# A change to a kernel

A Trainium2 kernel in raw Bass. Each change is traced through the code before it is run; then its result is given, and at the end why.

## The inputs

From the reference program:

~~~python
kernel_name = 'mk_recurrent_d1_jaxref_r8_0e30f8'
~~~

The reference program's inputs, by name, type and shape:

~~~text
L0_attn_x: float32 [4, 512, 256]
L0_attn_Wq: float32 [256, 128]
L0_attn_Wk: float32 [256, 128]
L0_attn_Wkg1: float32 [256, 16]
L0_attn_Wkg2: float32 [16, 128]
L0_attn_bkg2: float32 [128]
L0_attn_Wv: float32 [256, 256]
L0_attn_Wg: float32 [256, 256]
L0_attn_bg: float32 [256]
L0_attn_Wo: float32 [256, 256]
L0_attn_ln1_w: float32 [256]
L0_attn_ln2_w: float32 [256]
L0_attn_W1: float32 [256, 704]
L0_attn_W3: float32 [256, 704]
L0_attn_W2: float32 [704, 256]
L0_ffn_router_w: float32 [16, 256]
L0_ffn_expert_bias: float32 [16]
L0_ffn_gate_proj: float32 [16, 256, 224]
L0_ffn_up_proj: float32 [16, 256, 224]
L0_ffn_down_proj: float32 [16, 224, 256]
~~~

## The kernel

This version passes the check below. Parts that the changes do not touch are left out, as marked.

~~~python
from contextlib import ExitStack
import concourse.bass as bass
from concourse import mybir
F32 = mybir.dt.float32
F32R = mybir.dt.float32r
F16 = mybir.dt.float16
I32 = mybir.dt.int32
U32 = mybir.dt.uint32
ALU = mybir.AluOpType
ACT = mybir.ActivationFunctionType
AX = mybir.AxisListType
P = 128
EPS = 1e-5
RSQRT_MAGIC = 0x5F3759DF
NEG_HALF_MAGIC = RSQRT_MAGIC - 0x400000 + 0x40000000
NEWTON = 3
def sem_chain(eng, sem, base, per=0, it=0, between=None):
    count = [base]
    def step(ins):
        if ins is None:
            return count[0]
        count[0] += 1
        ins.then_inc(sem, 1)
        if between:
            between()
        eng.wait_ge(sem, it * per + count[0])
        return count[0]
    return step
def build_block(nc, x, Wq, Wk, Wkg1, Wkg2, bkg2, Wv, Wg, bg, Wo, ln1_w, ln2_w, W1, W3, W2,
                router_w, expert_bias, gate_proj, up_proj, down_proj, out):
    B, L, D = x.shape
    T = B * L
    NT = T // P
    TPB = L // P
    KC = D // P
    E, _, I = gate_proj.shape
    F = W1.shape[1]
    QK = Wq.shape[1]
    R = Wkg1.shape[1]
    H = 16
    KD = QK // H
    HD = D // H
    DH = HD // KC
    KS = float(HD) ** -0.5
    NORMALIZER = 16.0
    TOP = 4
    SLOT_TILES = -(-(T * TOP // P + E - 1) // 4) * 4
    SLOTS = SLOT_TILES * P
    ROW = D + 2 + E
    SCALE_C, TOKEN_C, WEIGHT_C = D, D + 1, D + 2
    HK = I // 2
    IC = 2
    assert QK == P and D == 2 * P and B * H * KD * HD == 4 * P * HD and L == 512
    QC, KCOL, ZC, VC, GC = 0, QK, 2 * QK, 3 * QK, 3 * QK + D
    WA = 3 * QK + 2 * D
    FT = [(c * P, min(P, F - c * P)) for c in range((F + P - 1) // P)]
    NF = len(FT)
    FULL = F // P * P
    REST = F - FULL
    assert 2 * REST == P
    HP = [slice(0, P)] * (NF - 1) + [slice(REST, P)]
    xr = x.rearrange("b l d -> (b l) d").rearrange("(t p) d -> p t d", p=P)
    outr = out.rearrange("b l d -> (b l) d").rearrange("(t p) d -> p t d", p=P)
    v_dram = nc.dram_tensor("v_scratch", (B, HD, H, L), F32, kind="Internal").ap()
    rows_dram = nc.dram_tensor("rows_scratch", (SLOTS, ROW), F32, kind="Internal").ap()
    y_dram = [nc.dram_tensor(f"y_scratch{i}", (T + P, D), F32, kind="Internal").ap() for i in range(2)]
    with ExitStack() as ctx:
        def sem(name):
            return ctx.enter_context(nc.semaphore(name))
        def sb(name, shape, dt, scope=ctx):
            return scope.enter_context(nc.sbuf_tensor(name, shape, dt))
        xn = sb("xn", [P, NT, D], F32)
        ident = sb("ident", [P, P], F32)
        ident16 = sb("ident16", [P, P], F16)
# ... lines 75 to 97 left out
        att = ExitStack()
# ... lines 99 to 107 left out
        vt = sb("vt", [P, 2, L], F32, pre1)
        pre1.close()
        vrep = sb("vrep", [P, 2, 2, L], F32, att)
        kv = sb("kv", [P, 2, 2, L], F32, att)
        st = sb("st", [P, 2, 2, L], F32, att)
        qs = sb("qs", [P, 2, 2, L], F32, att)
        zrow_f = sb("zrow", [P, 2 * P + 32], F32, att)
        zrow = zrow_f[:, 0:ROW]
        sb("fill1", [P, KC * 2 * I - 2 * P - 32], F32, att)
        g_sb = sb("g_sb", [P, KC, T], F32, att)
        wo = sb("wo", [P, KC, D], F32, att)
        w13 = sb("w13", [P, 2, KC, 2 * F], F16, att)
        w2 = sb("w2", [P, NF, D], F32, att)
# ... lines 121 to 132 left out
        def rsb(name, shape=(P, NT, E), dt=F32):
            return sb(name, list(shape), dt, rt)
# ... lines 135 to 144 left out
        sm = rsb("sm", (P, NT))
        wgt = rsb("wgt")
# ... lines 147 to 164 left out
        rows = sb("rows", [P, NT, ROW], F32, att)
# ... lines 166 to 175 left out
        grow = [sb(f"grow{i}", [P, TPB], F32, att) for i in range(4)]
        att.close()
        UN = 16
        w_gu_f = sb("w_gu", [P, E + 1, KC * 2 * I], F32)
        w_gu = w_gu_f[:, :, :].bitcast(F16).rearrange("p e (a c n) -> p e a c n", a=2, c=KC)
        gu_raw = w_gu_f[:, :, :].rearrange("p e (c n) -> p e c n", c=KC)
        X = sb("X", [P, UN, ROW], F32)
        X16 = X[:, :, :].bitcast(F16)
        sb("fill2", [P, KC * T + KC * D - UN * ROW], F32)
        xT = sb("xT", [P, 2, 2, KC, P], F16)
        y = sb("y", [P, UN, D], F32)
        sl = sb("sl", [P, 2, I], F32)
        h = sb("h", [P, 2, I], F32)
        hT = sb("hT", [HK, 2, IC, P], F32)
        xback_f = sb("xback", [P, NT, D], F32)
        wd = sb("wd", [HK, E, IC, D], F32)
        sum_f = w_gu_f[:, :, :].rearrange("p e n -> p (e n)")
        turn_ps = ctx.enter_context(nc.psum_tensor("turn_ps", [P, 2, 512], F32))
        mm_ps = ctx.enter_context(nc.psum_tensor("mm_ps", [P, 4, 512], F32))
        sum_ps = ctx.enter_context(nc.psum_tensor("sum_ps", [P, 2, 512], F32))
        PS = T0, T1 = [turn_ps[:, i, :] for i in range(2)]
        M = [mm_ps[:, i, :] for i in range(4)]
        O0, O1 = [sum_ps[:, i, :] for i in range(2)]
        K_BANK, A_BANK = M[3], O1
        NBANK = 3
        s = {n: sem(n) for n in """
            const_pool const_dve x_in0 x_in1 x_in2 x_in3 wa_in wz_in small_in stats rsq_seed rsq_done1 rsq_seed2
            rsq_done2 xn_ready anh_ready anl_ready wk1_t wk1_copied wz_ready rw_t wprep_act wprep_dve w13_in
            wo_in w2_in zero_fill tp_ready tp_evac proj_ready evac_act evac_dve zb_ready zln_ready zls_ready
            a_ready logits_ready dve_chain pool_chain act_chain exp_ready m16_ready cum_ready route_ready ex_in
            scatter zero_row ln1k_ready cscale wv_mean wv_ready dve_max vt_ready vt_out0 vt_out1 prep_done lg_ready vr_in0 vr_in1
            k_bank a_bank kv_ready st_ready qs_ready gla_used oT_evac pool_turn act_turn tpo_ready sq_ready
            head_dve on_ready tpb_ready gs_ready og_ready wo_ready xb_ready ms_ready
            row_dve row_rstd an2_ready tpn_ready an2hi_ready an2lo_ready gu_ready sg_ready hf_ready w2_ready xc_ready y_zero ew_ready ewh_ready wd_in xt_ready xe_ready eg_ready sl_ready
            hm_ready ht_ready he_ready dn_ready ye_ready y_out0 y_out1 y_slots act_turn3 xr_in ysum_ready
            silu_ready tile_chain tiles_named fin_mul out_ready out_done""".split()}
        y_out = [s["y_out0"], s["y_out1"]]
        x_in = [sem(f"row_in{i}") for i in range(UN)]
        raw_in = [sem(f"raw_in{i}") for i in range(E // 2)]
        vr_in = [s["vr_in0"], s["vr_in1"]]
        vt_out = [s["vt_out0"], s["vt_out1"]]
        def rsqrt_seed(step, r, v, magic=RSQRT_MAGIC):
            step(nc.vector.tensor_scalar(r.bitcast(I32), v.bitcast(I32), 1, None, ALU.logical_shift_right))
            nc_i = nc.vector.tensor_scalar(r.bitcast(I32), r.bitcast(I32), -1.0, float(magic), ALU.mult, ALU.add)
            return nc_i
        def rsqrt_newton(eng, step, r, v, t):
            for n in range(NEWTON):
                step(eng.tensor_tensor(t, r, r, ALU.mult))
                step(eng.tensor_tensor(t, t, v, ALU.mult))
                step(eng.tensor_scalar(t, t, -0.5, 1.5, ALU.mult, ALU.add))
                ins = eng.tensor_tensor(r, r, t, ALU.mult)
                if n < NEWTON - 1:
                    step(ins)
            return ins
        def rsqrt_newton_neg(step, r, neg_half_v, t):
            for n in range(NEWTON):
                step(nc.vector.tensor_tensor(t, r, r, ALU.mult))
                step(nc.vector.tensor_tensor(t, t, neg_half_v, ALU.mult))
                ins = nc.vector.scalar_tensor_tensor(out=r, in0=t, scalar=1.5, in1=r, op0=ALU.add, op1=ALU.mult)
                if n < NEWTON - 1:
                    step(ins)
            return ins
        xq = [s[f"x_in{c}"] for c in range(B)]
        NSMALL = 2 + 1 + KC + 1
        NWPREP = 4 * KC + KC + 1
        WK1p = T0[0:R, 0:KC * P].rearrange("p (c n) -> p c n", c=KC)
        RWp = T1[:, 0:KC * E].rearrange("p (c n) -> p c n", c=KC)
        Zp = M[0][:, 0:KC * QK].rearrange("p (c n) -> p c n", c=KC)
        def hk_view(ap, from_hk):
            return ap.rearrange("p (h k) -> p k h", k=KD) if from_hk else ap.rearrange("p (k h) -> p k h", k=KD)
        def wparts(c, part):
            w = lambda col: w_a[:, part, c, col:col + QK]
            for col, scale in ((QC, ln1[:, c:c + 1]), (KCOL, ln1k[:, c:c + 1])):
                yield hk_view(w(col), False), hk_view(wa_raw[:, c, col:col + QK], True), scale
            for col in (VC, GC):
                yield (w_a[:, part, c, col:col + D].rearrange("p (d h) -> p d h", d=HD),
                       wa_raw[:, c, col:col + D].rearrange("p (h d) -> p d h", d=HD), ln1[:, c:c + 1])
        def triple(pe, out_ap, pairs):
            for n, (lhsT, rhs) in enumerate(pairs):
                last = nc.tensor.matmul(out_ap, lhsT, rhs, start=(n == 0), stop=(n == len(pairs) - 1))
            return last
        U = HD // 2
        TOK = lambda b: bass.ds(b * L, L)
        TILES = lambda b, i=0, n=TPB: bass.ds(b * TPB + i, n)
        pair_bc = lambda ap: ap.rearrange("p (a l) -> p a l", a=1).to_broadcast((P, 2, L))
        def wait(eng, sem_, value):
            if not isinstance(value, int) or value > 0:
                eng.wait_ge(sem_, value)
        def turns(eng, step_fn):
            batch = lambda i: i if 0 <= i < B else None
            for it in range(B + 2):
                for u in range(U):
                    step_fn(batch(it), batch(it - 1), batch(it - 2), u)
        head4 = lambda ap: ap.rearrange("p (t h) -> p t h", t=TPB)
        def attention_over(eng):
            eng.wait_ge(s["xc_ready"], 2 * B + 2)
        GROUPS = SLOT_TILES // UN
        def expert(eng, t):
            return eng.value_load(tile_expert[0:1, bass.ds(t, 1)], min_val=0, max_val=E - 1)
        PIECES = NT // 2
        TPP = NT // PIECES
# ... lines 277 to 279 left out
        def experts_at(c, u):
            if not isinstance(c, int):
                return ()
            e = (c - B + 2) * U + u - 1
            return (E - 2, E - 1) if e == E - 2 else (e,) if e >= 0 else ()
        block = ctx.enter_context(nc.Block())
        @block.sync
        def _(sp):
# ... lines 288 to 306 left out
            def store_values(b):
                for c in range(2):
                    sp.wait_ge(s["vt_ready"], b * 2 + (c + 1))
                    sp.dma_start(v_dram[bass.ds(b, 1), c * DH:(c + 1) * DH].rearrange("b d h l -> (b d h) l"),
                                 vt[:, c, :]).then_inc(vt_out[c], 16)
            def load_values(b, u):
                for j in range(2):
                    src = v_dram[bass.ds(b, 1), 2 * u + j].rearrange("b h l -> (b h) l")
                    sp.dma_start(vrep[:, u % 2, j, :], bass.AP(tensor=src.tensor, offset=src.offset,
                                                               ap=[[0, KD], [L, H], [1, L]])).then_inc(vr_in[u % 2], 16)
            with sp.Fori(0, B - 1) as b:
                store_values(b)
# ... lines 319 to 333 left out
            sp.wait_ge(s["zero_fill"], 16 * NT)
            sp.wait_ge(s["y_zero"], 16 * U)
            def load_gate_up(e):
                for i, w in enumerate((gate_proj, up_proj)):
                    sp.dma_start(gu_raw[:, e + 1, :, i * I:(i + 1) * I],
                                 w[e].rearrange("(c p) n -> p c n", p=P)).then_inc(raw_in[e // 2], 16)
            for e in range(E):
                load_gate_up(e)
            def load_down(e0, e1):
                sp.dma_start(wd[:, e0:e1, :, :].rearrange("p e i d -> p (e i) d"),
                             down_proj[e0:e1].rearrange("e (i p) d -> p (e i) d", p=HK)).then_inc(s["wd_in"], 16)
            def load_rows(g, u):
                sp.dma_start(X[:, u, :], rows_dram[bass.ds((g * UN + u) * P, P), :]).then_inc(x_in[u], 16)
            sp.wait_ge(s["tpn_ready"], KC * B)
            sp.wait_ge(s["scatter"], 16 * NT * TOP)
            for u in range(UN):
                load_rows(0, u)
            load_down(0, E - 2)
            sp.wait_ge(s["gu_ready"], 2 * NF * B)
            load_down(E - 2, E)
            attention_over(sp)
            sp.dma_start(xback_f[:, :, :], xr).then_inc(s["xr_in"], 16)
            with sp.Fori(1, GROUPS) as g:
                for u in range(UN):
                    sp.wait_ge(s["y_slots"], g * UN + (u + 3))
                    load_rows(g, u)
            for i in range(2):
                sp.wait_ge(y_out[i], 16 * SLOT_TILES // 2)
            sp.wait_ge(s["eg_ready"], SLOT_TILES + 2)
            for c in range(PIECES):
                for i, dst in enumerate((ysum, ysum2)):
                    sp.dma_start(dst[c].rearrange("p (t d) -> p t d", t=TPP),
                                 y_dram[i].rearrange("(t p) d -> p t d", p=P)[:, c * TPP:(c + 1) * TPP, :])\
                        .then_inc(x_in[c], 16)
            for c in range(PIECES):
                sp.wait_ge(s["out_ready"], c + 1)
                sp.dma_start(outr[:, c * TPP:(c + 1) * TPP, :], ysum[c].rearrange("p (t d) -> p t d", t=TPP))\
                    .then_inc(s["out_done"], 16)
            sp.wait_ge(s["out_done"], 16 * PIECES)
        @block.gpsimd
        def _(pool):
            step = sem_chain(pool, s["pool_chain"], 0)
            step(nc.gpsimd.memset(zrow[:, :], 0.0))
            nc.gpsimd.iota(zrow[:, TOKEN_C:TOKEN_C + 1].bitcast(U32), pattern=[[0, 1]], base=T,
                           channel_multiplier=1).then_inc(s["zero_row"], 1)
            step(nc.gpsimd.iota(rows[:, :, TOKEN_C:TOKEN_C + 1].bitcast(U32), pattern=[[P, NT], [0, 1]], base=0,
                                channel_multiplier=1))
            for m in (ident, ident16):
                step(nc.gpsimd.memset(m[:, :], 0.0))
                step(nc.gpsimd.affine_select(out=m[:, :], in_=m[:, :], compare_op=ALU.not_equal, fill=1.0, base=0,
                                             pattern=[[-1, P]], channel_multiplier=1))
            step(nc.gpsimd.memset(ones16[:, :], 1.0))
# ... lines 386 to 394 left out
            nc.gpsimd.iota(tile_no[:, :], pattern=[[1, SLOT_TILES]], base=0, channel_multiplier=0,
                           allow_small_or_imprecise_dtypes=True).then_inc(s["const_pool"], 1)
            pool.wait_ge(s["rsq_seed"], 1)
            rsqrt_newton(nc.gpsimd, step, rstd[:, :], rs_v[:, 0, :], rs_v[:, 1, :]).then_inc(s["rsq_done1"], 1)
            pool.wait_ge(s["rsq_seed2"], 1)
            rsqrt_newton(nc.gpsimd, step, r1[:, :], rs_v[:, 2, :], rs_v[:, 3, :]).then_inc(s["rsq_done2"], 1)
            pool.wait_ge(s["rsq_done2"], 1)
            for t in range(NT):
# ... lines 403 to 414 left out
            def scatter(n):
                for _, (t, j) in zip(range(n), scatters):
                    nc.gpsimd.indirect_dma_start(
                        rows_dram, bass.IndirectOffsetOnAxis(ap=slot_u[:, j, t:t + 1], axis=0),
                        rows[:, t, :], None).then_inc(s["scatter"], 16)
            pool.sem_inc(s["qs_ready"], 2)
            def step_fn(a, b, c, u):
# ... lines 422 to 436 left out
            pool.sem_inc(s["y_slots"], UN)
            pool.wait_ge(s["y_zero"], 16 * U)
            def add_out(g, u):
                pool.wait_ge(s["ye_ready"], g * UN + (u + 3))
                wait(pool, y_out[u % 2], g * (16 * UN // 2) + 16 * (u // 2))
                pool.sem_inc(s["y_slots"], 1)
                nc.gpsimd.indirect_dma_start(
                    y_dram[u % 2], bass.IndirectOffsetOnAxis(ap=X[:, u, TOKEN_C:TOKEN_C + 1].bitcast(U32), axis=0),
                    y[:, u, :], None, compute_op=ALU.add).then_inc(y_out[u % 2], 16)
            for u in range(UN):
                add_out(0, u)
            with pool.Fori(1, GROUPS) as g:
                for u in range(UN):
                    add_out(g, u)
            pool.wait_ge(s["xr_in"], 16)
            for c in range(PIECES):
                pool.wait_ge(s["fin_mul"], c + 1)
                nc.gpsimd.tensor_tensor(ysum[c], ysum[c], xback[c], ALU.add).then_inc(s["out_ready"], 1)
        @block.scalar
        def _(act):
# ... lines 457 to 460 left out
            with nc.allow_non_contiguous_dma(reason="a few hundred numbers"):
                act.dma_start(ln1[:, :], ln1_w.rearrange("(c p) -> p c", p=P)).then_inc(s["small_in"], 16)
                act.dma_start(ln2[:, :], ln2_w.rearrange("(c p) -> p c", p=P)).then_inc(s["small_in"], 16)
                def strided(w, offset, ap):
                    return bass.AP(tensor=w.tensor, offset=w.offset + offset, ap=ap)
                act.dma_start(bz[:, :], strided(bkg2, 0, [[1, KD], [KD, H], [1, 1]])).then_inc(s["small_in"], 16)
# ... lines 467 to 485 left out
            def zero(rows, sem_):
                n, w = rows.shape[0] // P, rows.shape[1]
                act.dma_start(rows.rearrange("(n p) c -> p n c", p=P),
                              zrow[:, 0:w].rearrange("p (a c) -> p a c", a=1).to_broadcast((P, n, w))).then_inc(s[sem_], 16)
            def evac_rows(t, j):
                act.wait_ge(s["tp_ready"], t + 1)
                nc.scalar.activation(anT[:, :, :, bass.ds(t * P, P)],
                                     PS[j % 2].rearrange("p (a c n) -> p a c n", a=2, c=KC),
                                     ACT.Copy).then_inc(s["tp_evac"], 1)
            def turn(b, more):
                def evac(i, out_ap, **kw):
                    act.wait_ge(s["proj_ready"], b * 7 + (i + 1))
                    nc.scalar.activation(out_ap, M[i % 4], kw.get("func", ACT.Copy),
                                         **({"bias": kw["bias"]} if "bias" in kw else {})).then_inc(s["evac_act"], 1)
                def next_rows(j):
                    zero(rows_dram[bass.ds((b * TPB + j) * (SLOTS // NT), SLOTS // NT)], "zero_fill")
                    if more:
                        evac_rows((b + 1) * TPB + j, j)
# ... lines 504 to 526 left out
            def fill_bank(bank, src, a, ready):
                nc.scalar.activation(bank, src[:, TOK(a)], ACT.Copy).then_inc(s[ready], 1)
# ... lines 529 to 540 left out
            def gate_silu(c, m):
                act.wait_ge(s["gu_ready"], c * 2 * NF + (2 * m + 1))
                act.wait_ge(s["hf_ready"], c * NF + (m + 1))
                nc.scalar.activation(sg[HP[m], m % 2, :], M[2 * m % NBANK][0:FT[m][1], :], ACT.Silu).then_inc(s["sg_ready"], 1)
            def step_fn(a, b, c, u):
# ... lines 546 to 550 left out
                if b is not None:
# ... lines 552 to 569 left out
                    if u == 7:
                        act.wait_ge(s["row_rstd"], b + 1)
                        wait(act, s["tpn_ready"], b * KC)
                        act.sem_inc(s["act_turn"], 1)
                        for t in range(TPB):
                            nc.scalar.activation(an2[:, t, :], xn[:, TILES(b, t, 1), :].rearrange("p a d -> p (a d)"), ACT.Copy,
                                                 scale=grow[1][:, t:t + 1]).then_inc(s["an2_ready"], 1)
                if a is not None and u == U - 1 and a + 1 < B:
                    act.wait_ge(s["kv_ready"], (a + 1) * U + 2)
# ... lines 579 to 581 left out
                if b is not None and u == 7:
                    for i in range(KC):
                        act.wait_ge(s["tpn_ready"], b * KC + (i + 1))
                        if i == 0:
                            wait(act, s["gu_ready"], b * 2 * NF)
                        nc.scalar.activation(an2T[:, 0, i, :], PS[i], ACT.Copy).then_inc(s["an2hi_ready"], 1)
                if a is not None and u in (4, 7):
                    half = u == 7
                    act.wait_ge(s["gla_used"], a * U + (2 + (8 if half else 4)))
                    wait(act, s["tpo_ready"], a * 2)
                    nc.scalar.activation(oT[:, int(half), :], O0, ACT.Copy).then_inc(s["oT_evac"], 1)
                for e in experts_at(c, u):
                    act.wait_ge(raw_in[e // 2], 64)
                    wait(act, s["ew_ready"], e)
                    nc.scalar.activation(w_gu[:, e, 0, :, :], gu_raw[:, e + 1, :, :], ACT.Copy).then_inc(s["ewh_ready"], 1)
            turns(act, step_fn)
            act.wait_ge(s["act_turn"], 4 * B)
            attention_over(act)
            act.sem_inc(s["he_ready"], 2)
            act.sem_inc(s["ye_ready"], 2)
            def tile_silu(g, u):
                t = g * UN
                act.wait_ge(s["eg_ready"], t + (u + 3))
                act.wait_ge(s["hm_ready"], t + (u + 1))
                nc.scalar.activation(sl[:, u % 2, :], M[u % 2][:, 0:I], ACT.Silu, scale=X[:, u, SCALE_C:SCALE_C + 1])\
                    .then_inc(s["sl_ready"], 1)
            def tile_rest(g, u):
                t = g * UN
                act.wait_ge(s["ht_ready"], t + (u + 3))
                act.wait_ge(s["dn_ready"], t + (u + 1))
                nc.scalar.activation(hT[:, u % 2, :, :], M[2 + u % 2][0:HK, 0:IC * P].rearrange("p (i n) -> p i n", i=IC),
                                     ACT.Copy).then_inc(s["he_ready"], 1)
            def tile_out(g, u):
                t = g * UN
                e = expert(act, t + u)
                act.wait_ge(s["dn_ready"], t + (u + 3))
                act.wait_ge(s["y_slots"], g * UN + (u + 3))
                act.sem_inc(s["act_turn3"], 1)
                nc.scalar.activation(y[:, u, :], sum_ps[:, u % 2, 0:D], ACT.Copy, scale=X[:, u, bass.ds(e + WEIGHT_C, 1)])\
                    .then_inc(s["ye_ready"], 1)
            def tiles(g, first, last):
                for u in range(UN):
                    if not (last and u == UN - 1):
                        tile_silu(g + (u + 1) // UN, (u + 1) % UN)
                    tile_rest(g, u)
                    if u > 0:
                        tile_out(g, u - 1)
                    elif not first:
                        tile_out(g - 1, UN - 1)
                if last:
                    tile_out(g, UN - 1)
# ... lines 633 to 639 left out
            for c in range(PIECES):
                act.wait_ge(s["ysum_ready"], c + 1)
                nc.scalar.activation(ysum2[c], ysum[c], ACT.Silu).then_inc(s["silu_ready"], 1)
        @block.vector
        def _(dve):
# ... lines 645 to 749 left out
            def first_recurrence():
                for u in range(U):
                    yield from recurrence(0, u)
                    yield
            first = first_recurrence()
            early = 6
            def between():
                nonlocal early
                early -= 1
                if early >= 0 or summed:
                    next(first, None)
# ... lines 761 to 765 left out
            LG = O1[:, 0:NT * E].rearrange("p (t e) -> p t e", e=E)
# ... lines 767 to 776 left out
            flat = lambda ap: ap.rearrange("p t e -> p (t e)")
            nc.vector.tensor_tensor(prod[:, :, :], lg[:, :, :], un(mx[:, :]), ALU.subtract).then_inc(s["ex_in"], 1)
            v4 = m8[:, :, TOP - 1:TOP].to_broadcast((P, NT, E))
            step(nc.vector.tensor_tensor(gt[:, :, :], lg[:, :, :], v4, ALU.is_gt))
# ... lines 781 to 787 left out
            step(nc.vector.tensor_tensor(Msel[:, :, :], gt[:, :, :], eq[:, :, :], ALU.add))
            nc.vector.tensor_copy(M16[:, :, :], Msel[:, :, :]).then_inc(s["m16_ready"], 1)
            dve.wait_ge(s["exp_ready"], 1)
            step(nc.vector.tensor_tensor(wgt[:, :, :], ex[:, :, :], Msel[:, :, :], ALU.mult))
            step(nc.vector.tensor_reduce(sm[:, :], wgt[:, :, :], AX.X, ALU.add))
            step(nc.vector.reciprocal(sm[:, :], sm[:, :]))
            step(nc.vector.tensor_tensor(rows[:, :, WEIGHT_C:ROW], wgt[:, :, :], un(sm[:, :]), ALU.mult))
            dve.wait_ge(s["cum_ready"], 1)
            summed = True
            CUM = T0[:, 0:NT * E].rearrange("p (t e) -> p t e", e=E)
            TOT = T0[:, NT * E:2 * NT * E].rearrange("p (t e) -> p e t", e=E)
            step(nc.vector.tensor_copy(tot[:, :, :], TOT))
            step(nc.vector.tensor_tensor_scan(flat(inc[:, :, :]), flat(restart[:, :, :]), flat(tot[:, :, :]), 0.0,
# ... lines 801 to 819 left out
            def name_tiles():
                step = sem_chain(dve, s["tile_chain"], 0)
                step(nc.vector.tensor_tensor(owner[:, :, :],
                                             ntc[0:1, :].rearrange("p (a e) -> p a e", a=1).to_broadcast((1, SLOT_TILES, E)),
                                             tile_no[:, :].rearrange("p (t a) -> p t a", a=1).to_broadcast((1, SLOT_TILES, E)),
                                             ALU.is_le))
                step(nc.vector.tensor_reduce(own1[:, :], owner[:, :, :], AX.X, ALU.add))
                nc.vector.tensor_scalar(tile_expert[:, 0:SLOT_TILES], own1[:, :], float(E - 1), None, ALU.min)\
                    .then_inc(s["tiles_named"], 1)
# ... lines 829 to 831 left out
            dve.sem_inc(s["hf_ready"], 2)
            dve.sem_inc(s["xc_ready"], 2)
            def split_low(c, u):
                for e in experts_at(c, u - 1):
                    dve.wait_ge(s["ewh_ready"], e + 1)
                    nc.vector.tensor_tensor(w_gu[:, e, 1, :, :], gu_raw[:, e + 1, :, :], w_gu[:, e, 0, :, :],
                                            ALU.subtract).then_inc(s["ew_ready"], 1)
            dve.sem_inc(s["xe_ready"], 2)
            def rows_out(g, u):
                dve.wait_ge(s["xt_ready"], g * UN + (u + 1))
                wait(dve, s["eg_ready"], g * UN + (u + 1) if not (isinstance(g, int) and g == 0 and u < 2) else 0)
                nc.vector.tensor_copy(xT[:, u % 2, :, :, :].rearrange("p a c n -> p (a c n)"), PS[u % 2]).then_inc(s["xe_ready"], 1)
            def gated(c, m):
                up = M[(2 * m + 1) % NBANK] if m < NF - 1 else M[2 * m % NBANK]
                dve.wait_ge(s["sg_ready"], c * NF + (m + 1))
                dve.wait_ge(s["gu_ready"], c * 2 * NF + (2 * m + 2))
                if m == 0:
                    dve.wait_ge(s["w2_ready"], c * 2 + 2)
                nc.vector.tensor_tensor(h_mlp[HP[m], m, :], up[HP[m], :], sg[HP[m], m % 2, :],
                                        ALU.mult).then_inc(s["hf_ready"], 1)
            AHEAD = {0: (0, 1), 1: (2,), 2: (3,), 3: ()}
            def add_mlp(c):
                for i in range(2):
                    dve.wait_ge(s["w2_ready"], c * 2 + (i + 3))
                    xt = xn[:, TILES(c, 2 * i, 2), :].rearrange("p t d -> p (t d)")
                    nc.vector.tensor_tensor(xt, M[(2 * NF - 1 + i) % NBANK], xt, ALU.add).then_inc(s["xc_ready"], 1)
            def step_fn(a, b, c, u):
                if a is not None and a > 0:
# ... lines 860 to 868 left out
                if b is not None:
# ... lines 870 to 884 left out
                    if u == 6:
                        for i in range(2):
                            dve.wait_ge(s["wo_ready"], b * 2 + (i + 1))
                            xt = xn[:, TILES(b, 2 * i, 2), :].rearrange("p t d -> p (t d)")
                            nc.vector.tensor_tensor(xt, PS[i], xt, ALU.add).then_inc(s["xb_ready"], 1)
                    if u == 6:
                        chain = sem_chain(dve, s["row_dve"], 0, 2 + 3 * NEWTON, b)
# ... lines 892 to 894 left out
                        rsqrt_newton_neg(chain, grow[1][:, :], grow[0][:, :], grow[2][:, :])\
                            .then_inc(s["row_rstd"], 1)
                    if u == 7:
                        for i in range(KC):
                            dve.wait_ge(s["an2hi_ready"], b * KC + (i + 1))
                            nc.vector.tensor_tensor(an2T[:, 1, i, :], PS[i], an2T[:, 0, i, :],
                                                    ALU.subtract).then_inc(s["an2lo_ready"], 1)
                if c is not None:
                    split_low(c, u)
                    if u < NF:
                        gated(c, u)
                if b is not None and u == 4:
                    dve.wait_ge(s["gs_ready"], b + 1)
                    for i in range(2):
                        dve.wait_ge(s["tpb_ready"], b * 2 + (i + 1))
                        nc.vector.tensor_tensor(gs[:, i, :], PS[i], gs[:, i, :], ALU.mult).then_inc(s["og_ready"], 1)
                if c is not None:
                    if u == 7 and isinstance(c, int) and c == B - 1:
                        rows_out(0, 0)
                        rows_out(0, 1)
                        split_low(c, u + 1)
                    if u == 7 and c == B - 1:
                        add_mlp(c)
            turns(dve, step_fn)
            attention_over(dve)
            dve.sem_inc(s["hm_ready"], 2)
            def hidden(g, u):
                dve.wait_ge(s["sl_ready"], g * UN + (u + 1))
                dve.wait_ge(s["ht_ready"], g * UN + (u + 1))
                nc.vector.scalar_tensor_tensor(out=h[:, u % 2, :], in0=M[u % 2][:, I:2 * I], scalar=X[:, u, SCALE_C:SCALE_C + 1],
                                               in1=sl[:, u % 2, :], op0=ALU.mult, op1=ALU.mult).then_inc(s["hm_ready"], 1)
            def tiles(g, last):
                for u in range(UN):
                    if not (last and u >= UN - 2):
                        rows_out(g + (u + 2) // UN, (u + 2) % UN)
                    if not (last and u == UN - 1):
                        hidden(g + (u + 1) // UN, (u + 1) % UN)
            hidden(0, 0)
            with dve.Fori(0, GROUPS - 1) as g:
                tiles(g, False)
            tiles(GROUPS - 1, True)
            def scaled(c):
                dve.wait_ge(s["silu_ready"], c + 1)
                nc.vector.tensor_tensor(ysum[c], ysum2[c], xn[:, c * TPP:(c + 1) * TPP, :].rearrange("p t d -> p (t d)"),
                                        ALU.mult).then_inc(s["fin_mul"], 1)
            for c in range(PIECES):
                dve.wait_ge(x_in[c], 16 * GROUPS + 32)
                nc.vector.tensor_tensor(ysum[c], ysum[c], ysum2[c], ALU.add).then_inc(s["ysum_ready"], 1)
                if c > 0:
                    scaled(c - 1)
            scaled(PIECES - 1)
        @block.tensor
        def _(pe):
# ... lines 948 to 960 left out
            def turn_rows(t, j):
                pe.wait_ge(s["anl_ready"], t + 1)
                pe.wait_ge(s["tp_evac"], t + 1)
                for n in range(2 * KC):
                    last = nc.tensor.matmul(PS[j % 2][:, n * P:(n + 1) * P],
                                            rows16[:, bass.ds(t, 1), n * P:(n + 1) * P].rearrange("p a d -> p (a d)"),
                                            ident16[:, :], start=True, stop=True)
                last.then_inc(s["tp_ready"], 1)
            def turn(b, more):
# ... lines 970 to 974 left out
                for i, col in enumerate(cols):
# ... lines 976 to 979 left out
                    if i < TPB:
                        t = b * TPB + i
                        triple(pe, O1[:, bass.ds(t * E, E)],
                               [(anT[:, hl, c, bass.ds(t * P, P)], rw[:, wl, c, :])
                                for c in range(KC) for hl, wl in ((0, 0), (0, 1), (1, 0))]).then_inc(s["logits_ready"], 1)
                        if more:
                            turn_rows((b + 1) * TPB + i, i)
# ... lines 987 to 994 left out
            nc.tensor.matmul(T0[:, 0:NT * E], before16[:, :], sel, start=True, stop=True)
            nc.tensor.matmul(T0[:, NT * E:2 * NT * E], ones16[:, :], sel, start=True, stop=True).then_inc(s["cum_ready"], 1)
            pe.wait_ge(s["lg_ready"], 1)
            pe.wait_ge(s["evac_dve"], 3 * B + 2)
            pe.wait_ge(s["evac_act"], 4 * B + 2)
            pe.sem_inc(s["gla_used"], 2)
            pe.sem_inc(s["w2_ready"], 2)
            def read_out(a, u):
                pe.wait_ge(s["qs_ready"], a * U + (u + 3))
                if u % 4 == 0:
                    pe.wait_ge(s["oT_evac"], a * 2 + (u // 4 + 2))
                for j in range(2):
                    dd = (2 * u + j) % DH
                    off = P - H - dd * H
                    last = nc.tensor.matmul(O0, sumk[:, off:off + P], qs[:, u % 2, j, :],
                                            start=(dd == 0), stop=(dd == DH - 1))
                last.then_inc(s["gla_used"], 1)
            def transpose_rows(g, u):
                pe.wait_ge(x_in[u], 16 * (g + 1))
                pe.wait_ge(s["xe_ready"], g * UN + (u + 1))
                for n in range(2 * KC):
                    last = nc.tensor.matmul(PS[u % 2][:, n * P:(n + 1) * P], X16[:, u, n * P:(n + 1) * P], ident16[:, :],
                                            start=True, stop=True)
                last.then_inc(s["xt_ready"], 1)
            def w2_products(c, u):
                if isinstance(c, int) and c == B - 1 and u == 6:
                    pe.wait_ge(s["an2lo_ready"], KC * B)
                    transpose_rows(0, 0)
                    transpose_rows(0, 1)
                pe.wait_ge(s["hf_ready"], c * NF + (NF + 2))
                for t in (2 * (u - NF), 2 * (u - NF) + 1):
                    last = triple(pe, M[(2 * NF - 1 + u - NF) % NBANK][:, (t % 2) * D:(t % 2 + 1) * D],
                                  [(h_mlp[HP[m], m, t * P:(t + 1) * P], w2[HP[m], m, :]) for m in range(NF)])
                last.then_inc(s["w2_ready"], 1)
            def gate_up_mlp(c, m):
                if m == 0:
                    pe.wait_ge(s["an2lo_ready"], c * KC + KC)
                    pe.wait_ge(s["xc_ready"], c * 2 + 2)
                last = m == NF - 1
                for i in range(1 if last else 2):
                    if i == 0:
                        pe.wait_ge(s["hf_ready"], c * NF + (m + 1))
                    else:
                        wait(pe, s["sg_ready"], c * NF + m)
                    col = 2 * FULL if last else i * FULL + m * P
                    triple(pe, M[(2 * m + i) % NBANK],
                           [(w13[:, wl, kc, col:col + P], an2T[:, hl, kc, :])
                            for kc in range(KC) for hl, wl in ((0, 0), (0, 1), (1, 0))])\
                        .then_inc(s["gu_ready"], 2 if last else 1)
            def step_fn(a, b, c, u):
                if c is not None and u < NF:
# ... lines 1046 to 1048 left out
                if b is not None:
                    if u == 0:
                        wait(pe, s["an2lo_ready"], b * KC)
                        if b == 0:
                            pe.wait_ge(s["route_ready"], 1)
# ... lines 1054 to 1075 left out
                    if u == 7:
                        for t in range(TPB):
                            pe.wait_ge(s["an2_ready"], b * 4 + (t + 1))
                            for i in range(KC):
                                last = nc.tensor.transpose(PS[i][:, t * P:(t + 1) * P], an2[:, t, i * P:(i + 1) * P], ident[:, :])
                                if t == TPB - 1:
                                    last.then_inc(s["tpn_ready"], 1)
                if c is not None and u >= NF:
                    w2_products(c, u)
# ... lines 1085 to 1089 left out
            attention_over(pe)
            pe.sem_inc(s["eg_ready"], 2)
            pe.sem_inc(s["ht_ready"], 2)
            pe.sem_inc(s["dn_ready"], 2)
            def gate_up(g, u, e):
                pe.wait_ge(s["ew_ready"], e + 1)
                pe.wait_ge(s["xe_ready"], g * UN + (u + 3))
                pe.wait_ge(s["hm_ready"], g * UN + (u + 1))
                triple(pe, M[u % 2][:, 0:2 * I],
                       [(xT[:, u % 2, hl, kc, :], w_gu[:, bass.ds(e, 1), wl, kc, :].rearrange("p a n -> p (a n)"))
                        for kc in range(KC) for hl, wl in ((0, 0), (0, 1), (1, 0))]).then_inc(s["eg_ready"], 1)
            def transpose_hidden(g, u):
                pe.wait_ge(s["hm_ready"], g * UN + (u + 3))
                pe.wait_ge(s["he_ready"], g * UN + (u + 1))
                for i in range(IC):
                    last = nc.tensor.transpose(M[2 + u % 2][0:HK, i * P:(i + 1) * P], h[:, u % 2, i * HK:(i + 1) * HK], ident[:, :])
                last.then_inc(s["ht_ready"], 1)
            def down(g, u, e):
                pe.wait_ge(s["he_ready"], g * UN + (u + 3))
                pe.wait_ge(s["ye_ready"], g * UN + (u + 1))
                triple(pe, sum_ps[:, u % 2, 0:D],
                       [(hT[:, u % 2, i, :], wd[:, bass.ds(e, 1), i, :].rearrange("p a n -> p (a n)")) for i in range(IC)])\
                    .then_inc(s["dn_ready"], 1)
            def tiles(g, first, last):
                for u in range(UN):
                    if not (last and u == UN - 1):
                        e_next = expert(pe, g * UN + u + 1)
                    if not (last and u >= UN - 2):
                        transpose_rows(g + (u + 2) // UN, (u + 2) % UN)
                    if not (last and u == UN - 1):
                        gate_up(g + (u + 1) // UN, (u + 1) % UN, e_next)
                    transpose_hidden(g, u)
                    if u > 0:
                        down(g, u - 1, e_before)
                    elif not first:
                        down(g - 1, UN - 1, expert(pe, g * UN - 1))
                    e_before = e if u > 0 else expert(pe, g * UN)
                    e = e_next
                if last:
                    down(g, UN - 1, e_before)
            gate_up(0, 0, e_first)
            pe.wait_ge(s["wd_in"], 32)
            tiles(0, True, False)
            with pe.Fori(1, GROUPS - 1) as g:
                tiles(g, False, False)
            tiles(GROUPS - 1, False, True)
_INS = [f"L0_attn_{n}" for n in ("x", "Wq", "Wk", "Wkg1", "Wkg2", "bkg2", "Wv", "Wg", "bg", "Wo", "ln1_w", "ln2_w",
                                 "W1", "W3", "W2")] + \
       [f"L0_ffn_{n}" for n in ("router_w", "expert_bias", "gate_proj", "up_proj", "down_proj")]
_OUTS = [((4, 512, 256), "float32")]
def kernel(**inputs):
# ... lines 1141 to 1146 left out
    for name in _INS:
        a = _np.ascontiguousarray(inputs[name])
        arrays[f"in_{name}_dram"] = a
        args.append(nc.dram_tensor(f"in_{name}_dram", a.shape, _mybir.dt.from_np(a.dtype), kind="ExternalInput").ap())
    for i, (shape, dtype) in enumerate(_OUTS):
        dt = _mybir.dt.from_np(_np.dtype(dtype))
        args.append(nc.dram_tensor(f"out_{i}_dram", shape, dt, kind="ExternalOutput").ap())
# ... lines 1154 to 1157 left out
~~~

## The check

Each version is built for the chip and then run in the instruction-level simulator with its race detector on. The run must end, and the outputs must be finite and agree with the reference within bounds. A version can fail by a data race, a semaphore race, a deadlock, NaN or inf, wrong values, a read of memory that it has not written, or a refusal by the build. The simulator fills memory that was never written with NaN and refuses most reads of bytes that still belong to an earlier tile.

## Change 1, to the kernel above

~~~diff
--- before.py
+++ after.py
@@ -46,7 +46,8 @@
     TOP = 4
     SLOT_TILES = -(-(T * TOP // P + E - 1) // 4) * 4
     SLOTS = SLOT_TILES * P
-    ROW = D + 2 + E
+    META = 2 + E
+    ROW = D + 32
     SCALE_C, TOKEN_C, WEIGHT_C = D, D + 1, D + 2
     HK = I // 2
     IC = 2
@@ -111,7 +112,7 @@
         kv = sb("kv", [P, 2, 2, L], F32, att)
         st = sb("st", [P, 2, 2, L], F32, att)
         qs = sb("qs", [P, 2, 2, L], F32, att)
-        zrow_f = sb("zrow", [P, 2 * P + 32], F32, att)
+        zrow_f = sb("zrow", [P, ROW], F32, att)
         zrow = zrow_f[:, 0:ROW]
         sb("fill1", [P, KC * 2 * I - 2 * P - 32], F32, att)
         g_sb = sb("g_sb", [P, KC, T], F32, att)
@@ -179,10 +180,11 @@
         w_gu_f = sb("w_gu", [P, E + 1, KC * 2 * I], F32)
         w_gu = w_gu_f[:, :, :].bitcast(F16).rearrange("p e (a c n) -> p e a c n", a=2, c=KC)
         gu_raw = w_gu_f[:, :, :].rearrange("p e (c n) -> p e c n", c=KC)
-        X = sb("X", [P, UN, ROW], F32)
-        X16 = X[:, :, :].bitcast(F16)
-        sb("fill2", [P, KC * T + KC * D - UN * ROW], F32)
-        xT = sb("xT", [P, 2, 2, KC, P], F16)
+        SUB = 4
+        RING = UN // SUB
+        xT = sb("xT", [P, RING, 2 * KC, SUB * P], F16)
+        meta = sb("meta", [P, UN, META], F32)
+        sb("fill2", [P, KC * T + KC * D + 2 * KC * P - RING * KC * SUB * P - UN * META], F32)
         y = sb("y", [P, UN, D], F32)
         sl = sb("sl", [P, 2, I], F32)
         h = sb("h", [P, 2, I], F32)
@@ -206,11 +208,13 @@
             scatter zero_row ln1k_ready cscale wv_mean wv_ready dve_max vt_ready vt_out0 vt_out1 prep_done lg_ready vr_in0 vr_in1
             k_bank a_bank kv_ready st_ready qs_ready gla_used oT_evac pool_turn act_turn tpo_ready sq_ready
             head_dve on_ready tpb_ready gs_ready og_ready wo_ready xb_ready ms_ready
-            row_dve row_rstd an2_ready tpn_ready an2hi_ready an2lo_ready gu_ready sg_ready hf_ready w2_ready xc_ready y_zero ew_ready ewh_ready wd_in xt_ready xe_ready eg_ready sl_ready
+            row_dve row_rstd an2_ready tpn_ready an2hi_ready an2lo_ready gu_ready sg_ready hf_ready w2_ready xc_ready y_zero ew_ready ewh_ready wd_in eg_ready sl_ready
             hm_ready ht_ready he_ready dn_ready ye_ready y_out0 y_out1 y_slots act_turn3 xr_in ysum_ready
             silu_ready tile_chain tiles_named fin_mul out_ready out_done""".split()}
         y_out = [s["y_out0"], s["y_out1"]]
-        x_in = [sem(f"row_in{i}") for i in range(UN)]
+        xt_in = [sem(f"xt_in{i}") for i in range(RING)]
+        meta_in = [sem(f"meta_in{i}") for i in range(RING)]
+        sum_in = [sem(f"sum_in{i}") for i in range(NT // 2)]
         raw_in = [sem(f"raw_in{i}") for i in range(E // 2)]
         vr_in = [s["vr_in0"], s["vr_in1"]]
         vt_out = [s["vt_out0"], s["vt_out1"]]
@@ -342,21 +346,30 @@
             def load_down(e0, e1):
                 sp.dma_start(wd[:, e0:e1, :, :].rearrange("p e i d -> p (e i) d"),
                              down_proj[e0:e1].rearrange("e (i p) d -> p (e i) d", p=HK)).then_inc(s["wd_in"], 16)
-            def load_rows(g, u):
-                sp.dma_start(X[:, u, :], rows_dram[bass.ds((g * UN + u) * P, P), :]).then_inc(x_in[u], 16)
+            row_halves = rows_dram.bitcast(F16)
+            def load_turned(g, r):
+                sp.dma_start_transpose(xT[:, r, :, :], row_halves[bass.ds((g * UN + r * SUB) * P, SUB * P), 0:2 * D])\
+                    .then_inc(xt_in[r], 16)
+            def load_meta(g, r):
+                sp.dma_start(meta[:, r * SUB:(r + 1) * SUB, :],
+                             rows_dram[bass.ds((g * UN + r * SUB) * P, SUB * P), D:D + META].rearrange("(t p) c -> p t c", p=P))\
+                    .then_inc(meta_in[r], 16)
             sp.wait_ge(s["tpn_ready"], KC * B)
             sp.wait_ge(s["scatter"], 16 * NT * TOP)
-            for u in range(UN):
-                load_rows(0, u)
+            for r in range(RING):
+                load_turned(0, r)
+                load_meta(0, r)
             load_down(0, E - 2)
             sp.wait_ge(s["gu_ready"], 2 * NF * B)
             load_down(E - 2, E)
             attention_over(sp)
             sp.dma_start(xback_f[:, :, :], xr).then_inc(s["xr_in"], 16)
             with sp.Fori(1, GROUPS) as g:
-                for u in range(UN):
-                    sp.wait_ge(s["y_slots"], g * UN + (u + 3))
-                    load_rows(g, u)
+                for r in range(RING):
+                    sp.wait_ge(s["eg_ready"], (g - 1) * UN + (r * SUB + SUB + 2))
+                    load_turned(g, r)
+                    sp.wait_ge(s["y_slots"], g * UN + (r * SUB + SUB + 2))
+                    load_meta(g, r)
             for i in range(2):
                 sp.wait_ge(y_out[i], 16 * SLOT_TILES // 2)
             sp.wait_ge(s["eg_ready"], SLOT_TILES + 2)
@@ -364,7 +377,7 @@
                 for i, dst in enumerate((ysum, ysum2)):
                     sp.dma_start(dst[c].rearrange("p (t d) -> p t d", t=TPP),
                                  y_dram[i].rearrange("(t p) d -> p t d", p=P)[:, c * TPP:(c + 1) * TPP, :])\
-                        .then_inc(x_in[c], 16)
+                        .then_inc(sum_in[c], 16)
             for c in range(PIECES):
                 sp.wait_ge(s["out_ready"], c + 1)
                 sp.dma_start(outr[:, c * TPP:(c + 1) * TPP, :], ysum[c].rearrange("p (t d) -> p t d", t=TPP))\
@@ -376,6 +389,7 @@
             step(nc.gpsimd.memset(zrow[:, :], 0.0))
             nc.gpsimd.iota(zrow[:, TOKEN_C:TOKEN_C + 1].bitcast(U32), pattern=[[0, 1]], base=T,
                            channel_multiplier=1).then_inc(s["zero_row"], 1)
+            step(nc.gpsimd.memset(rows[:, :, D + META:ROW], 0.0))
             step(nc.gpsimd.iota(rows[:, :, TOKEN_C:TOKEN_C + 1].bitcast(U32), pattern=[[P, NT], [0, 1]], base=0,
                                 channel_multiplier=1))
             for m in (ident, ident16):
@@ -441,7 +455,7 @@
                 wait(pool, y_out[u % 2], g * (16 * UN // 2) + 16 * (u // 2))
                 pool.sem_inc(s["y_slots"], 1)
                 nc.gpsimd.indirect_dma_start(
-                    y_dram[u % 2], bass.IndirectOffsetOnAxis(ap=X[:, u, TOKEN_C:TOKEN_C + 1].bitcast(U32), axis=0),
+                    y_dram[u % 2], bass.IndirectOffsetOnAxis(ap=meta[:, u, 1:2].bitcast(U32), axis=0),
                     y[:, u, :], None, compute_op=ALU.add).then_inc(y_out[u % 2], 16)
             for u in range(UN):
                 add_out(0, u)
@@ -601,9 +615,11 @@
             act.sem_inc(s["ye_ready"], 2)
             def tile_silu(g, u):
                 t = g * UN
+                if u % SUB == 0:
+                    act.wait_ge(meta_in[u // SUB], 16 * (g + 1))
                 act.wait_ge(s["eg_ready"], t + (u + 3))
                 act.wait_ge(s["hm_ready"], t + (u + 1))
-                nc.scalar.activation(sl[:, u % 2, :], M[u % 2][:, 0:I], ACT.Silu, scale=X[:, u, SCALE_C:SCALE_C + 1])\
+                nc.scalar.activation(sl[:, u % 2, :], M[u % 2][:, 0:I], ACT.Silu, scale=meta[:, u, 0:1])\
                     .then_inc(s["sl_ready"], 1)
             def tile_rest(g, u):
                 t = g * UN
@@ -617,7 +633,7 @@
                 act.wait_ge(s["dn_ready"], t + (u + 3))
                 act.wait_ge(s["y_slots"], g * UN + (u + 3))
                 act.sem_inc(s["act_turn3"], 1)
-                nc.scalar.activation(y[:, u, :], sum_ps[:, u % 2, 0:D], ACT.Copy, scale=X[:, u, bass.ds(e + WEIGHT_C, 1)])\
+                nc.scalar.activation(y[:, u, :], sum_ps[:, u % 2, 0:D], ACT.Copy, scale=meta[:, u, bass.ds(e + 2, 1)])\
                     .then_inc(s["ye_ready"], 1)
             def tiles(g, first, last):
                 for u in range(UN):
@@ -791,7 +807,7 @@
             step(nc.vector.tensor_tensor(wgt[:, :, :], ex[:, :, :], Msel[:, :, :], ALU.mult))
             step(nc.vector.tensor_reduce(sm[:, :], wgt[:, :, :], AX.X, ALU.add))
             step(nc.vector.reciprocal(sm[:, :], sm[:, :]))
-            step(nc.vector.tensor_tensor(rows[:, :, WEIGHT_C:ROW], wgt[:, :, :], un(sm[:, :]), ALU.mult))
+            step(nc.vector.tensor_tensor(rows[:, :, WEIGHT_C:WEIGHT_C + E], wgt[:, :, :], un(sm[:, :]), ALU.mult))
             dve.wait_ge(s["cum_ready"], 1)
             summed = True
             CUM = T0[:, 0:NT * E].rearrange("p (t e) -> p t e", e=E)
@@ -836,11 +852,6 @@
                     dve.wait_ge(s["ewh_ready"], e + 1)
                     nc.vector.tensor_tensor(w_gu[:, e, 1, :, :], gu_raw[:, e + 1, :, :], w_gu[:, e, 0, :, :],
                                             ALU.subtract).then_inc(s["ew_ready"], 1)
-            dve.sem_inc(s["xe_ready"], 2)
-            def rows_out(g, u):
-                dve.wait_ge(s["xt_ready"], g * UN + (u + 1))
-                wait(dve, s["eg_ready"], g * UN + (u + 1) if not (isinstance(g, int) and g == 0 and u < 2) else 0)
-                nc.vector.tensor_copy(xT[:, u % 2, :, :, :].rearrange("p a c n -> p (a c n)"), PS[u % 2]).then_inc(s["xe_ready"], 1)
             def gated(c, m):
                 up = M[(2 * m + 1) % NBANK] if m < NF - 1 else M[2 * m % NBANK]
                 dve.wait_ge(s["sg_ready"], c * NF + (m + 1))
@@ -910,8 +921,6 @@
                         nc.vector.tensor_tensor(gs[:, i, :], PS[i], gs[:, i, :], ALU.mult).then_inc(s["og_ready"], 1)
                 if c is not None:
                     if u == 7 and isinstance(c, int) and c == B - 1:
-                        rows_out(0, 0)
-                        rows_out(0, 1)
                         split_low(c, u + 1)
                     if u == 7 and c == B - 1:
                         add_mlp(c)
@@ -921,12 +930,10 @@
             def hidden(g, u):
                 dve.wait_ge(s["sl_ready"], g * UN + (u + 1))
                 dve.wait_ge(s["ht_ready"], g * UN + (u + 1))
-                nc.vector.scalar_tensor_tensor(out=h[:, u % 2, :], in0=M[u % 2][:, I:2 * I], scalar=X[:, u, SCALE_C:SCALE_C + 1],
+                nc.vector.scalar_tensor_tensor(out=h[:, u % 2, :], in0=M[u % 2][:, I:2 * I], scalar=meta[:, u, 0:1],
                                                in1=sl[:, u % 2, :], op0=ALU.mult, op1=ALU.mult).then_inc(s["hm_ready"], 1)
             def tiles(g, last):
                 for u in range(UN):
-                    if not (last and u >= UN - 2):
-                        rows_out(g + (u + 2) // UN, (u + 2) % UN)
                     if not (last and u == UN - 1):
                         hidden(g + (u + 1) // UN, (u + 1) % UN)
             hidden(0, 0)
@@ -938,7 +945,7 @@
                 nc.vector.tensor_tensor(ysum[c], ysum2[c], xn[:, c * TPP:(c + 1) * TPP, :].rearrange("p t d -> p (t d)"),
                                         ALU.mult).then_inc(s["fin_mul"], 1)
             for c in range(PIECES):
-                dve.wait_ge(x_in[c], 16 * GROUPS + 32)
+                dve.wait_ge(sum_in[c], 32)
                 nc.vector.tensor_tensor(ysum[c], ysum[c], ysum2[c], ALU.add).then_inc(s["ysum_ready"], 1)
                 if c > 0:
                     scaled(c - 1)
@@ -1009,18 +1016,7 @@
                     last = nc.tensor.matmul(O0, sumk[:, off:off + P], qs[:, u % 2, j, :],
                                             start=(dd == 0), stop=(dd == DH - 1))
                 last.then_inc(s["gla_used"], 1)
-            def transpose_rows(g, u):
-                pe.wait_ge(x_in[u], 16 * (g + 1))
-                pe.wait_ge(s["xe_ready"], g * UN + (u + 1))
-                for n in range(2 * KC):
-                    last = nc.tensor.matmul(PS[u % 2][:, n * P:(n + 1) * P], X16[:, u, n * P:(n + 1) * P], ident16[:, :],
-                                            start=True, stop=True)
-                last.then_inc(s["xt_ready"], 1)
             def w2_products(c, u):
-                if isinstance(c, int) and c == B - 1 and u == 6:
-                    pe.wait_ge(s["an2lo_ready"], KC * B)
-                    transpose_rows(0, 0)
-                    transpose_rows(0, 1)
                 pe.wait_ge(s["hf_ready"], c * NF + (NF + 2))
                 for t in (2 * (u - NF), 2 * (u - NF) + 1):
                     last = triple(pe, M[(2 * NF - 1 + u - NF) % NBANK][:, (t % 2) * D:(t % 2 + 1) * D],
@@ -1093,10 +1089,11 @@
             pe.sem_inc(s["dn_ready"], 2)
             def gate_up(g, u, e):
                 pe.wait_ge(s["ew_ready"], e + 1)
-                pe.wait_ge(s["xe_ready"], g * UN + (u + 3))
+                if u % SUB == 0:
+                    pe.wait_ge(xt_in[u // SUB], 16 * (g + 1))
                 pe.wait_ge(s["hm_ready"], g * UN + (u + 1))
                 triple(pe, M[u % 2][:, 0:2 * I],
-                       [(xT[:, u % 2, hl, kc, :], w_gu[:, bass.ds(e, 1), wl, kc, :].rearrange("p a n -> p (a n)"))
+                       [(xT[:, u // SUB, hl * KC + kc, u % SUB * P:(u % SUB + 1) * P], w_gu[:, bass.ds(e, 1), wl, kc, :].rearrange("p a n -> p (a n)"))
                         for kc in range(KC) for hl, wl in ((0, 0), (0, 1), (1, 0))]).then_inc(s["eg_ready"], 1)
             def transpose_hidden(g, u):
                 pe.wait_ge(s["hm_ready"], g * UN + (u + 3))
@@ -1114,8 +1111,6 @@
                 for u in range(UN):
                     if not (last and u == UN - 1):
                         e_next = expert(pe, g * UN + u + 1)
-                    if not (last and u >= UN - 2):
-                        transpose_rows(g + (u + 2) // UN, (u + 2) % UN)
                     if not (last and u == UN - 1):
                         gate_up(g + (u + 1) // UN, (u + 1) % UN, e_next)
                     transpose_hidden(g, u)
~~~

### Trace

1. The hunks, in order.
- `META = 2 + E`, `ROW = D + 32` = 288: widens `rows_dram` and `rows`.
- `zrow_f` becomes `[P, ROW]`.
- `X`, `X16` go; `xT` becomes `[P, RING, 2*KC, SUB*P]` F16, `meta` is new, `fill2` is resized.
- `xt_ready`, `xe_ready`, `x_in` go; `xt_in`, `meta_in`, `sum_in` come.
- SP: `load_rows` becomes `load_turned` (transposing DMA) and `load_meta`; new loop waits on `eg_ready`, `y_slots`; final loads increment `sum_in`.
- Pool: memset of `rows[:, :, D+META:ROW]`; the scatter index comes from `meta[:, u, 1:2]`.
- ACT: wait on `meta_in`; scales come from `meta`.
- DVE: weights go to `WEIGHT_C:WEIGHT_C+E`; `rows_out` and its seed go; `hidden` reads `meta`; the final wait is on `sum_in`.
- PE: `transpose_rows` goes; `gate_up` waits on `xt_in` and indexes the new `xT`.

2. Constants. D = 256, KC = 2, T = 2048, NT = 16, U = 8, UN = 16, RING = 4. `experts_at` for c = 3 gives e = 7 + u, reaching 14 at u = 7, which must be E - 2, so E = 16. META = 18, SLOT_TILES = ceil(79/4)*4 = 80, GROUPS = 5, PIECES = 8. `zrow_f` was 2*128 + 32 = 288 words and still is.

3. SBUF layout after `att.close()`, in fp32 words per partition from the end of `w_gu`. These tensors lie over attention tensors, which is what the fills pad for.
- Old: `X` 16*274 = 4384 at [0, 4384), `fill2` 4608 - 4384 = 224, `xT` 512 at [4608, 5120).
- New: `xT` 4*4*512 halves = 4096 words at [0, 4096), `meta` 288 at [4096, 4384), `fill2` 4096 + 512 + 512 - 4096 - 288 = 736, end 5120.
`y` and everything after keep their addresses. `xT` plus `meta` cover exactly the bytes of the old `X`, sized against `g_sb` (4096) and `wo` (512). Their first writes still follow `sp.wait_ge(s["tpn_ready"], KC * B)`, the wait that guarded `X`. The tensors listed after `rows` move up by 16*14 words = 896 bytes. Whether that shift lands one of them under a different later tensor depends on lines 121 to 175, which are left out.

4. Is the transposing DMA legal? The Trainium skill, "DMA: Bandwidth & Descriptors", requires an HWDGE queue, an SBUF destination, a 2-byte dtype, a partition count that is a multiple of 16 and 32-byte SBUF alignment. The issuer is SP, the dtype F16, the source 512 rows by 512 halves, the destination 128 partitions with slot size 4096 bytes. Element count: 512*512 = 128*4*512. The page warns that two transposing streams in flight together corrupt each other; all printed transposes come from SP, one stream. How a 2-D source maps onto a 3-D destination, the Trainium skill does not say. The old code set chunk n = columns n*128.. with `xT` ordered (a c n), so n = hl*KC + kc; the new index `hl * KC + kc` is the same chunk number, and column `u % SUB * P` picks the tile's 128 rows among 512.

5. Who writes the padding columns 274..287? In `rows`, the new memset, chained by `step` ahead of the iota and of the Pool scatters that read whole rows. In `rows_dram`, `zero` copies w = 288 columns of `zrow`, all of them memset. The DVE write now covers 258..273, disjoint from the memset range. The added `step` raises the `pool_chain` count inside `sem_chain`, which carries its own counter; no printed line waits on it by a constant. Both loads follow the waits on `zero_fill` and `scatter`.

6. `xT` read after write. `gate_up(g, u)` waits `xt_in[u // 4] >= 16*(g+1)` at u = 0, 4, 8, 12. `gate_up(0, 0)` waits 16 on `xt_in[0]`; `gate_up(4, 12)` waits 80 on `xt_in[3]`, the fifth load. Tiles u % 4 != 0 come later in PE's stream, behind that wait. One DMA per semaphore is in flight at a time, by step 7, so the count is unambiguous.

7. `xT` write after read. `eg_ready` is seeded with 2 and tile t brings it to t + 3. For g = 1, r = 0 the wait is 0 + 6 = 6, tile 3, the last reader of slot 0 in group 0. For g = 4, r = 3: 48 + 18 = 66, tile 63 = group 3, u = 15. Each matches the last reader.

8. `meta` write after read. `y_slots` is seeded with 16; `add_out` of tile t adds one, giving 16 + t + 1 (any earlier seed would be in lines 422 to 436, left out). `load_meta(1, 0)` waits 22, the increment inside `add_out(0, 5)`. Before it Pool waited `y_out[1] >= 32`: the scatters of tiles 1 and 3 are complete, each issued only after its predecessor on that semaphore. In `add_out(0, 4)` it waited `y_out[0] >= 32`: tiles 0 and 2. So the index reads of slots 0..3 are done. It also waited `ye_ready >= 8`, covering the ACT reads; DVE's `hidden` read precedes through `hm_ready`, `ht_ready`, `he_ready`, `dn_ready`. For g = 1, r = 3: 34, `add_out(1, 1)`, `y_out[1] >= 128` covers tile 15 and `add_out(1, 0)` covers tile 14. The old wait `u + 3` at u = 3 gives the same 22.

9. `meta` read after write. ACT waits `meta_in[u // 4]` in `tile_silu` at u % 4 == 0; `tile_silu(0, 0)` is called in lines 633 to 639, left out. DVE reads after `sl_ready`, Pool after `ye_ready`, both incremented by ACT instructions behind that wait.

10. Is there a cycle? SP order for g = 1: turned 0 (tile 3 multiplied), meta 0 (tile 5 out), turned 1 (tile 7), meta 1 (tile 9), ..., turned 3 (tile 15), meta 3 (tile 17 out). Tile 17 out needs `xT` and `meta` slot 0 of group 1, issued earlier, and on ACT `tile_out(17)` sits at u = 2 after `tile_silu(19)`, still slot 0. PE's `down(17)` follows `gate_up(19)`, also slot 0. Tile 20 needs slot 1, already issued. Last trip: meta 3 of g = 4 waits 82, tile 65, reachable the same way.

11. Waits removed. PE loses `x_in`, `xe_ready` and one `an2lo_ready >= 8`; these guarded `X`, `PS` and the old `xT`, and the expert loop no longer touches `PS`. `gate_up_mlp` keeps its own `an2lo_ready` wait. DVE loses `xt_ready` and `eg_ready` waits; `hidden` reads `M[u % 2]` after `sl_ready`, whose ACT instruction waited on `eg_ready`. `sum_in[c]` gets two increments of 16, so 32 means both landed. Semaphore count: 18 removed, 16 added.

12. No fault follows from the printed lines. The riskiest new access is the transposing write into `xT`: ordered by the `tpn_ready` wait on the first pass and `eg_ready >= (g-1)*UN + r*SUB + SUB + 2` afterwards. The open risks are the builder's acceptance of that DMA's shape and the 896-byte shift. A pass is the expected result.

Verdict before the run: it passes the check (chance of passing: 66 in 100).

### Result

The version passed the check. It also gave the right result on a Trainium2 chip.

## Why change 1 passed

A near version read memory that it had not written, or went out of bounds:

~~~text
RuntimeError: Attempt to read data for sbuf tensor rows (id: 89) accessed memory that's partially uninitialized
~~~

From that version to this one:

~~~diff
--- before.py
+++ after.py
@@ -390,4 +390,5 @@
             nc.gpsimd.iota(zrow[:, TOKEN_C:TOKEN_C + 1].bitcast(U32), pattern=[[0, 1]], base=T,
                            channel_multiplier=1).then_inc(s["zero_row"], 1)
+            step(nc.gpsimd.memset(rows[:, :, D + META:ROW], 0.0))
             step(nc.gpsimd.iota(rows[:, :, TOKEN_C:TOKEN_C + 1].bitcast(U32), pattern=[[P, NT], [0, 1]], base=0,
                                 channel_multiplier=1))
~~~

The version holds because every byte of the wider row has a writer before the row is read whole. `ROW = D + 32` is 288 words, while the data ends at `D + META` = 256 + 18 = 274, and the DVE write was narrowed to `rows[:, :, WEIGHT_C:WEIGHT_C + E]`, columns 258..273. Columns 274..287, 14 words a row, are new padding. `scatter` still sends `rows[:, t, :]`, all 288 columns.

The line that keeps this right is `step(nc.gpsimd.memset(rows[:, :, D + META:ROW], 0.0))`. `step` makes Pool wait for the memset's completion before anything later in its stream, the scatters included. In the kernel before the change `ROW = D + 2 + E` and the write to `WEIGHT_C:ROW` reached the last column, so no padding existed.

The near version lacks only that line. Its message names `rows` as "partially uninitialized"; the reader is likely the scatter, which the message does not name. The rule comes from the check and the message: here, a read of `rows` may cover only written bytes. `load_turned` takes halves `0:2 * D` and `load_meta` takes `D:D + META`, so the padding reaches neither; the near version on a chip is not run.

The ring reloads are closed by the `eg_ready` and `y_slots` waits; this version was also right on the chip.

The trace in hindsight. Step 5 decided it: it asked who writes columns 274..287 and named the memset, the line the near version lacks. Recounted: `fill2` 736, end 5120, shift 896 bytes, waits 6, 66, 22 and 34, semaphores 18 removed and 16 added.

The result settles both doubts of step 12: the build accepted the transposing DMA's shape, and the 896-byte shift caused no reported overlap. Step 4 took the chunk mapping from the old index; the right values confirm it. Steps 3, 8 and 9 rested partly on left-out lines and said so. Step 5 placed the scatter calls after the memset, though those calls are left out.

To carry over. When a row is padded wider than its data and some DMA still moves the whole row, list the columns each writer covers and find a write of the padding columns that is ordered before that DMA.
